# A change to a kernel

A Trainium2 kernel in Tile for eight cores. Each change is traced through the code before it is run; then its result is given, and at the end why.

## The inputs

From the reference program:

~~~python
kernel_name = 'mk_flamingo_gated_d2_seqx_r4_b24d50'
~~~

The reference program's inputs, by name, type and shape, before any split over the cores:

~~~text
x: bfloat16 [8, 112, 1024]
ctx_4096: bfloat16 [8, 375, 1024]
g_xattn: bfloat16 [2]
g_ffn: bfloat16 [2]
L0_xattn_Wq: bfloat16 [1024, 4096]
L0_xattn_Wk: bfloat16 [1024, 1024]
L0_xattn_Wv: bfloat16 [1024, 1024]
L0_xattn_Wo: bfloat16 [4096, 1024]
L0_xattn_q_norm_w: bfloat16 [128]
L0_xattn_k_norm_w: bfloat16 [128]
L0_ffn_weight: bfloat16 [1024, 1024]
L1_xattn_Wq: bfloat16 [1536, 1024]
L1_xattn_Wk: bfloat16 [384, 1024]
L1_xattn_Wv: bfloat16 [384, 1024]
L1_xattn_Wo: bfloat16 [1024, 1536]
L1_ffn_A: bfloat16 [8, 16, 1024]
L1_ffn_B: bfloat16 [8, 1024, 16]
L1_ffn_Wr: bfloat16 [8, 1024]
L1_ffn_br: bfloat16 [8]
~~~

## The kernel

This version passes the check below.

~~~python
import concourse.bass as bass
from concourse import mybir
from concourse.kernels.custom_comms.operand import get_peer_info
from concourse.libnrt import ArmIdentity
from concourse.masks import make_identity
AF = mybir.ActivationFunctionType
ALU = mybir.AluOpType
AX = mybir.AxisListType
BF = mybir.dt.bfloat16
F32 = mybir.dt.float32
L0 = 16
X0 = 128
NQ = 112
NC_ = 375
NKV = NQ + NC_
D = 1024
G0 = 8
HD1 = 96
def input_shard_spec():
    b = ("core_a", "core_b", "hbm")
    return {"x": (b, None, None), "ctx_4096": (b, None, None)}
def _bcast_rows(ap, parts, n, offset=0):
    return bass.AP(tensor=ap.tensor, offset=ap.offset + offset, ap=[[0, parts], [1, n]])
def kernel(tc, ins, outs):
    nc = tc.nc
    x = ins["x"][0]
    ctx = ins["ctx_4096"][0]
    out = outs[0]
    v, s, t, gp, sp = nc.vector, nc.scalar, nc.tensor, nc.gpsimd, nc.sync
    with tc.sbuf_pool(name="const", bufs=1) as cp, \
         tc.sbuf_pool(name="w", bufs=1) as wp, \
         tc.sbuf_pool(name="act", bufs=1) as ap_, \
         tc.sbuf_pool(name="ring", bufs=2) as rp, \
         tc.psum_pool(name="ps", bufs=1) as pp:
        def psum(tag, bufs, shape=(128, 512), dt=F32, name=None):
            return pp.tile(list(shape), dt, tag=tag, bufs=bufs, name=name or tag)
        sched = tc.manual_schedule(engines={mybir.EngineType.PE, mybir.EngineType.DVE, mybir.EngineType.SP, mybir.EngineType.Pool, mybir.EngineType.Activation})
        sched.__enter__()
        sync_dep = mybir.DependencyInfo(mybir.DependencyClass.Sync, mybir.DependencyReason.DATA)
        wq_hist = []
        def wload(out_, in_, lag=3):
            d = gp.dma_start(out=out_, in_=in_)
            if len(wq_hist) >= lag:
                tc.add_manual_dep(d.ins, wq_hist[-lag].ins.name, sync_dep, reason="bound the queued weight traffic")
            if not wq_hist:
                tc.add_manual_dep(d.ins, x_load.ins.name, sync_dep, reason="the context goes first")
            wq_hist.append(d)
        RB = 12
        def wtile(shape, name, dt=BF):
            return wp.tile(shape, dt, tag="w0", bufs=RB, name=name)
        xT = ap_.tile([128, 8, NQ], BF, name="xT")
        hT = ap_.tile([128, 8, 512], BF, name="hT")
        xin = ap_.tile([128, 4, D], BF, tag="kvB", name="xin")
        crows = [128, 128, NC_ - 256]
        sp.dma_start(out=xin[:, 0:2, :], in_=ctx[0:256, :].rearrange("(j p) d -> p j d", p=128))
        x_load = sp.dma_start(out=xin[0:NQ, 3, :], in_=x[:, :])
        ident = cp.tile([128, 128], BF, name="ident")
        make_identity(nc, ident[:])
        g4 = cp.tile([128, 4], BF, name="g4")
        s.dma_start(out=g4[:, 0:2], in_=_bcast_rows(ins["g_xattn"][:], 128, 2))
        s.dma_start(out=g4[:, 2:4], in_=_bcast_rows(ins["g_ffn"][:], 128, 2))
        qkw = cp.tile([128, 2], BF, name="qkw")
        brb = cp.tile([NQ, 8], BF, name="brb")
        wr = cp.tile([8, D], BF, name="wr")
        wk_src = ins["L0_xattn_Wk"].rearrange("(k p) n -> p k n", p=128)
        wk0 = []
        for c in range(2):
            w_ = wtile([128, 8, 512], "wk0")
            for e in range(2):
                if (c, e) == (0, 0):
                    sp.dma_start(out=w_[:, :, 0:256], in_=wk_src[:, :, 0:256])
                    sp.dma_start(out=xin[0:crows[2], 2, :], in_=ctx[256:NC_, :])
                else:
                    wload(w_[:, :, 256 * e:256 * e + 256], wk_src[:, :, 512 * c + 256 * e:512 * c + 256 * e + 256], lag=8)
            wk0.append(w_)
            if c == 0:
                gp.dma_start(out=qkw[:, 0:1], in_=ins["L0_xattn_q_norm_w"][:].rearrange("(p o) -> p o", o=1))
                gp.dma_start(out=qkw[:, 1:2], in_=ins["L0_xattn_k_norm_w"][:].rearrange("(p o) -> p o", o=1))
        wq_src = ins["L0_xattn_Wq"].rearrange("(k p) n -> p k n", p=128)
        wo_src = ins["L0_xattn_Wo"].rearrange("(c p) n -> p c n", p=128)
        wqs, wos = {}, {}
        def load_wq(g):
            wq = wqs[g] = wtile([128, 8, 512], "wq")
            for e in range(2):
                wload(wq[:, :, 256 * e:256 * e + 256], wq_src[:, :, 512 * g + 256 * e:512 * g + 256 * e + 256])
        def load_wo(g):
            wo = wos[g] = wtile([128, 4, D], "wo")
            for e in range(2):
                wload(wo[:, 2 * e:2 * e + 2, :], wo_src[:, 4 * g + 2 * e:4 * g + 2 * e + 2, :])
        load_wq(0)
        wv0 = []
        wv_src = ins["L0_xattn_Wv"].rearrange("(k p) n -> p k n", p=128)
        for c in range(2):
            w_ = wtile([128, 8, 512], "wv0")
            for e in range(2):
                wload(w_[:, :, 256 * e:256 * e + 256], wv_src[:, :, 512 * c + 256 * e:512 * c + 256 * e + 256])
            wv0.append(w_)
            if c == 0:
                load_wq(1)
                load_wo(0)
        ones_mean = cp.tile([128, 128], BF, name="ones_mean")
        v.memset(ones_mean[:], 1.0 / D)
        ones = cp.tile([128, 128], BF, name="ones")
        v.memset(ones[:], 1.0)
        eps = cp.tile([128, 3], F32, name="eps")
        v.memset(eps[:, 0:1], 1e-5)
        v.memset(eps[:, 1:2], 1e-6)
        v.memset(eps[:, 2:3], 128.0 * 1e-6)
        tg = cp.tile([128, 4], F32, name="tg")
        s.activation(out=tg[:], in_=g4[:], func=AF.Tanh)
        s.preload_act_table_set("natural_log_exp_and_others")
        tg16 = cp.tile([128, 1], F32, name="tg16")
        wqk = cp.tile([128, 1], F32, name="wqk")
        P = [cp.tile([NQ, 4, 512], BF, name=f"P{i}") for i in range(3)]
        for p_ in P:
            v.memset(p_[:, :, 0:L0], 0.0)
            v.memset(p_[:, :, L0 + NKV:512], 0.0)
        v.memset(hT[:, :, 0:L0], 0.0)
        h1 = ap_.tile([128, 8, 128], BF, name="h1")
        v.memset(h1[:, :, 0:L0], 0.0)
        class LayerNorm:
            def mean(self, src, tag, xc=None, sq=None):
                mp = psum(tag, 1, name="mp")
                for k in range(8):
                    t.matmul(mp[:, 0:NQ], ones_mean[:], src[:, k, :], start=k == 0, stop=k == 7)
                self.xc = xc if xc is not None else rp.tile([128, 8, NQ], BF, tag="xc", bufs=1, name="xc")[:]
                for i in (0, 4):
                    v.tensor_tensor(out=self.xc[:, i:i + 4, :], in0=src[:, i:i + 4, :], in1=mp[:, 0:NQ].unsqueeze(1).broadcast_to([128, 4, NQ]), op=ALU.subtract)
                self.sq = sq if sq is not None else rp.tile([128, 8, NQ], BF, tag="sq", bufs=1, name="sq")[:]
                for i in (0, 4):
                    s.activation(out=self.sq[:, i:i + 4, :], in_=self.xc[:, i:i + 4, :], func=AF.Square)
            def var(self, tag):
                vp = psum(tag, 1, name="vp")
                for k in range(8):
                    t.matmul(vp[:, 0:NQ], ones_mean[:], self.sq[:, k, :], start=k == 0, stop=k == 7)
                lnv = rp.tile([128, NQ], F32, tag="lnv", bufs=1, name="lnv")
                s.activation(out=lnv[:], in_=vp[:, 0:NQ], func=AF.Ln, bias=eps[:, 0:1])
                self.rstd = rp.tile([128, NQ], F32, tag="rstd", bufs=1, name="rstd")
                s.activation(out=self.rstd[:], in_=lnv[:], func=AF.Exp, scale=-0.5)
            def normed(self, dst):
                v.tensor_tensor(out=dst, in0=self.xc, in1=self.rstd[:].unsqueeze(1).broadcast_to([128, 8, NQ]), op=ALU.mult)
        filler = []
        def fill(ns):
            while filler and ns > 0:
                cost, fn = filler.pop(0)
                fn()
                ns -= cost
        KT = ap_.tile([128, 8, 512], BF, tag="kvA", name="KT")
        V0 = ap_.tile([128, 4, D], BF, tag="kvB", name="V0")
        kps, ksqs = {}, {}
        def k_ctx(h, lo=0, hi=NC_):
            if lo == 0:
                kps[h] = psum("sc", 3, name="kp") if h % 5 < 3 else psum("o", 2, name="kp")
            for k in range(8):
                t.matmul(kps[h][:, NQ + lo:NQ + hi], wk0[h // 4][:, k, 128 * (h % 4):128 * (h % 4) + 128], hT[:, k, X0 + lo:X0 + hi], start=k == 0, stop=k == 7)
        def k_lat(h):
            kp = kps[h]
            for k in range(8):
                t.matmul(kp[:, 0:NQ], wk0[h // 4][:, k, 128 * (h % 4):128 * (h % 4) + 128], hT[:, k, L0:X0], start=k == 0, stop=k == 7)
            ksq = ksqs[h] = rp.tile([128, NKV], BF, tag="ksq", name="ksq")
            s.activation(out=ksq[:], in_=kp[:, 0:NKV], func=AF.Square)
        def k_norm(h):
            kp = kps[h]
            ss = psum(("q", "av")[h % 2], 1, name="ss")
            t.matmul(ss[:, 0:NKV], ones[:], ksqs[h][:], start=True, stop=True)
            rk = rp.tile([128, NKV], F32, tag="rk", name="rk")
            s.activation(out=rk[:], in_=ss[:, 0:NKV], func=AF.Ln, scale=1.0 / 128.0, bias=eps[:, 1:2])
            s.activation(out=rk[:], in_=rk[:], func=AF.Exp, scale=-0.5)
            v.scalar_tensor_tensor(out=KT[:, h, 0:NKV], in0=kp[:, 0:NKV], scalar=wqk[:], in1=rk[:], op0=ALU.mult, op1=ALU.mult)
        def queue_proj(cost, mm, evac, tag="fl", bufs=1):
            box = []
            def step(k):
                if k == 0:
                    box.append(psum(tag, bufs, name="flp"))
                mm(box[0], k)
                if k == 7:
                    evac(box[0])
            for k in range(8):
                filler.append((cost, lambda k=k: step(k)))
        tok = lambda j: slice(128 * j, min(128 * j + 128, L0 + NKV))
        rows_of = lambda j: min(128, L0 + NKV - 128 * j)
        def q_v0(j, c, tag, bufs):
            rows = rows_of(j)
            def mm(p_, k):
                t.matmul(p_[0:rows, :], hT[:, k, tok(j)], wv0[c][:, k, :], start=k == 0, stop=k == 7)
            def evac(p_):
                if c == 0 and j < 2:
                    v.tensor_copy(out=V0[0:rows, j, 0:512], in_=p_[0:rows, :])
                else:
                    s.copy(out=V0[0:rows, j, 512 * c:512 * c + 512], in_=p_[0:rows, :])
            queue_proj(263, mm, evac, tag, bufs)
        QTs, rqs, PTs = {}, {}, {}
        last_turn = [None]
        qps, qsqs, smx, ATs = {}, {}, {}, {}
        def q_proj(g, half):
            wq = wqs[g]
            if half == 0:
                qps[g] = psum("q", 1, name="qp")
            qp = qps[g]
            for h in (2 * half, 2 * half + 1):
                for k in range(8):
                    t.matmul(qp[:, NQ * h:NQ * h + NQ], wq[:, k, 128 * h:128 * h + 128], hT[:, k, L0:X0], start=k == 0, stop=k == 7)
            if half == 1:
                qsq = qsqs[g] = rp.tile([128, 4 * NQ], BF, tag="qsq", name="qsq")
                s.activation(out=qsq[:], in_=qp[:, 0:4 * NQ], func=AF.Square)
                QT = QTs[g] = rp.tile([128, 4 * NQ], BF, tag="QT", name="QT")
                v.tensor_copy(out=QT[:], in_=qp[:, 0:4 * NQ])
        def q_norm(g):
            qsq = qsqs[g]
            qn = psum("av", 1, name="qn")
            for h in range(4):
                t.matmul(qn[0:NQ, h:h + 1], qsq[:, NQ * h:NQ * h + NQ], ones[:, 0:1], start=True, stop=True)
            lnq = rp.tile([NQ, 4], F32, tag="lnq", name="lnq")
            s.activation(out=lnq[:], in_=qn[0:NQ, 0:4], func=AF.Ln, bias=eps[0:NQ, 2:3])
            rq = rqs[g] = rp.tile([NQ, 4], F32, tag="rq", name="rq")
            s.activation(out=rq[:], in_=lnq[:], func=AF.Exp, scale=-0.5)
        def sm_tiles(key):
            smx[key] = [rp.tile([NQ, 4], F32, tag=n, name=n) for n in ("mx", "nb", "sm", "ri")]
        keys = slice(L0, L0 + NKV)
        def score0(g, h):
            if h == 0:
                sm_tiles(g)
            mx, nb, sm, ri = smx[g]
            Pt, sca = P[g % 3], rqs[g][:, h:h + 1]
            sc = psum("sc", 3, name="sc")
            t.matmul(sc[0:NQ, 0:NKV], QTs[g][:, NQ * h:NQ * h + NQ], KT[:, g, 0:NKV], start=True, stop=True)
            v.tensor_reduce(out=mx[:, h:h + 1], in_=sc[0:NQ, 0:NKV], op=ALU.max, axis=AX.X)
            v.tensor_scalar(out=nb[:, h:h + 1], in0=mx[:, h:h + 1], scalar1=sca, scalar2=-1.0, op0=ALU.mult, op1=ALU.mult)
            s.activation(out=Pt[:, h, keys], in_=sc[0:NQ, 0:NKV], func=AF.Exp, bias=nb[:, h:h + 1], scale=sca, accum_out=sm[:, h:h + 1])
        def norm0(g, h):
            _, _, sm, ri = smx[g]
            Pt = P[g % 3]
            v.reciprocal(out=ri[:, h:h + 1], in_=sm[:, h:h + 1])
            v.tensor_scalar(out=Pt[:, h, keys], in0=Pt[:, h, keys], scalar1=ri[:, h:h + 1], scalar2=None, op0=ALU.mult)
            n = 2 if g >= G0 - 2 else 4
            if h % n == n - 1:
                if h < 4 - n or n == 4:
                    PTs[g] = rp.tile([128, 16, NQ], BF, tag="PT", bufs=2, name="PT")
                last_turn[0] = sp.dma_start_transpose(out=PTs[g][:, 4 * (h + 1 - n):4 * (h + 1), :], in_=Pt[:, h + 1 - n:h + 1, :].rearrange("p h c -> p (h c)"))
                if (g, h) == (G0 - 2, 3):
                    last_wf()
        def attend(g):
            PTv = PTs[g][:].rearrange("p (h j) q -> p j h q", j=4)
            av = psum("av", 1, name="av")
            for j in range(4):
                rows = rows_of(j)
                t.matmul(av[:, 0:4 * NQ].rearrange("p (h q) -> p h q", h=4), V0[0:rows, j, 128 * g:128 * g + 128], PTv[0:rows, j], start=j == 0, stop=j == 3)
            AT = ATs[g] = rp.tile([128, 4 * NQ], BF, tag="AT", name="AT")
            s.copy(out=AT[:], in_=av[:, 0:4 * NQ])
        def o_mm(g, h, n):
            o_ = (oA, oB)[n // 4]
            t.matmul(o_[:, NQ * (n % 4):NQ * (n % 4) + NQ], wos[g][:, h, 128 * n:128 * n + 128], ATs[g][:, NQ * h:NQ * h + NQ],
                     start=(g == 0 and h == 0 and n % 4 == 0), stop=(g == G0 - 1 and h == 3), skip_group_check=True)
        def o_proj(g, half):
            for h in (2 * half, 2 * half + 1):
                for n in range(8):
                    o_mm(g, h, n)
        LAG = 2
        wa = wp.tile([128, 8, 144], BF, name="wa")
        wk1 = wp.tile([128, 8, 384], BF, name="wk1")
        wv1 = wp.tile([128, 8, 384], BF, name="wv1")
        load_wo(1)
        for w_, nm in ((wk1, "Wk"), (wv1, "Wv")):
            d = sp.dma_start_transpose(out=w_[:], in_=ins["L1_xattn_" + nm][:, :])
            tc.add_manual_dep(d.ins, wq_hist[-3].ins.name, sync_dep, reason="the first layer's weights go first")
        for g in range(2, G0):
            load_wq(g)
            load_wo(g)
        wf = []
        wf_src = ins["L0_ffn_weight"].rearrange("(k p) n -> p k n", p=128)
        for c in range(2):
            w_ = wtile([128, 8, 512], "wf")
            for e in range(2 - c):
                wload(w_[:, :, 256 * e:256 * e + 256], wf_src[:, :, 512 * c + 256 * e:512 * c + 256 * e + 256])
            wf.append(w_)
        def last_wf():
            wload(wf[1][:, :, 256:512], wf_src[:, :, 768:1024])
            tc.add_manual_dep(wq_hist[-1].ins, last_turn[0].ins.name, sync_dep, reason="behind the attention's transposes")
            gp.dma_start(out=brb[:], in_=_bcast_rows(ins["L1_ffn_br"][:], NQ, 8))
            gp.dma_start(out=wr[:], in_=ins["L1_ffn_Wr"][:, :])
        wq1 = []
        def load_q1():
            c = len(wq1)
            wq1.append(wtile([128, 8, 384], "wq1"))
            sp.dma_start_transpose(out=wq1[c][:], in_=ins["L1_xattn_Wq"][384 * c:384 * c + 384, :])
        KT1 = ap_.tile([HD1, 4, NKV], BF, name="KT1")
        V1 = ap_.tile([128, 4, 384], BF, name="V1")
        def q_k1(c, tag="fl", bufs=1):
            def mm(p_, k):
                t.matmul(p_[:, 0:NC_], wk1[:, k, 128 * c:128 * c + 128], hT[:, k, X0:L0 + NKV], start=k == 0, stop=k == 7)
            def evac(p_):
                i = 0
                while i < 4:
                    n = 4 * c + i
                    h, to = divmod(n, 3)
                    size = 1
                    while i + size < 4 and to + size < 3 and (i, to) in ((0, 0), (2, 0)) and size < (4, 2)[i // 2]:
                        size += 1
                    s.copy(out=KT1[32 * to:32 * to + 32 * size, h, NQ:NKV], in_=p_[32 * i:32 * i + 32 * size, 0:NC_])
                    i += size
            queue_proj(193, mm, evac, tag, bufs)
        def q_v1(j, tag="fl", bufs=1):
            rows = rows_of(j)
            def mm(p_, k):
                t.matmul(p_[0:rows, 0:384], hT[:, k, tok(j)], wv1[:, k, :], start=k == 0, stop=k == 7)
            def evac(p_):
                s.copy(out=V1[0:rows, j, :], in_=p_[0:rows, 0:384])
            queue_proj(198, mm, evac, tag, bufs)
        for j in range(4):
            q_v0(j, 0, *(("fl", 1) if j in (0, 3) else ("o", 2)))
        for j in range(4):
            q_v0(j, 1, *(("fl", 1) if j else ("o", 2)))
        def turn_in(j, rows, dst, tag):
            tp = psum(tag, 1, shape=(128, 8, 128), dt=BF, name="tin")
            for k in range(8):
                t.transpose(tp[:, k, 0:rows], xin[0:rows, j, 128 * k:128 * k + 128], ident[0:rows, 0:rows])
            v.tensor_copy(out=dst, in_=tp[:, :, 0:rows])
        ln0 = LayerNorm()
        place = lambda j: hT[:, :, X0 + 128 * j:X0 + 128 * j + crows[j]]
        turn_in(0, 128, place(0), "fl")
        turn_in(1, 128, place(1), "av")
        turn_in(3, NQ, xT[:], "fl")
        k_ctx(0, 0, 256)
        ln0.mean(xT, "q")
        turn_in(2, crows[2], place(2), "av")
        k_ctx(1, 0, 256)
        k_ctx(0, 256)
        k_ctx(1, 256)
        ln0.var("q")
        ln0.normed(hT[:, :, L0:X0])
        k_ctx(2)
        k_ctx(3)
        v.tensor_tensor(out=wqk[:], in0=qkw[:, 0:1], in1=qkw[:, 1:2], op=ALU.mult)
        v.tensor_scalar(out=tg16[:], in0=tg[:, 3:4], scalar1=16.0, scalar2=None, op0=ALU.mult)
        for h in range(8):
            k_lat(h)
            if h > 0:
                k_norm(h - 1)
            if 0 < h < 5:
                k_ctx(h + 3)
            if h > 4:
                fill(800)
        k_norm(7)
        q_proj(0, 0)
        q_proj(0, 1)
        fill(1050)
        q_norm(0)
        budget = {0: (1050, 1050, 1050), 1: (1050, 1050, 1050), 6: (772, 772, 0), 7: (0, 772, 0)}
        for g in range(G0):
            if g == 6:
                q_v1(1)
                q_v1(2)
                q_v1(3, "sc", 3)
                q_k1(0)
                q_k1(1, "sc", 3)
                q_k1(2, "sc", 3)
            score0(g, 0)
            if g == G0 - 1:
                fill(772)
                attend(g - LAG)
            score0(g, 1)
            norm0(g, 0)
            fill(budget.get(g, (1050, 1050, 0))[0])
            if g < G0 - 1:
                q_proj(g + 1, 0)
            if LAG <= g < G0 - 1:
                attend(g - LAG)
            score0(g, 2)
            norm0(g, 1)
            if g < G0 - 1:
                q_proj(g + 1, 1)
            fill(budget.get(g, (1050, 1050, 0))[1])
            score0(g, 3)
            norm0(g, 2)
            if g == LAG:
                oA = psum("o", 2, name="oA")
                oB = psum("o", 2, name="oB")
            if g >= LAG:
                o_proj(g - LAG, 0)
            fill(budget.get(g, (0, 0, 0))[2])
            if g < G0 - 1:
                q_norm(g + 1)
            norm0(g, 3)
            if g >= LAG:
                o_proj(g - LAG, 1)
        fill(4 * 198)
        attend(G0 - 2)
        fill(4 * 198)
        o_proj(G0 - 2, 0)
        o_proj(G0 - 2, 1)
        fill(6 * 193)
        attend(G0 - 1)
        fill(4 * 193)
        for p in range(2):
            for h in range(4):
                for n in range(4 * p, 4 * p + 4):
                    o_mm(G0 - 1, h, n)
        ws = rp.tile([128, 2, 8], F32, name="ws")
        wm = rp.tile([128, 8], BF, name="wm")
        junk = rp.tile([128, 8, NQ], BF, tag="sq", bufs=1, name="junk")
        def row_sums(eng, c, k):
            if eng is s:
                s.activation(out=junk[:].rearrange("p k q -> p (k q)")[:, 0:512], in_=wf[c][:, k, :], func=AF.Copy, accum_out=ws[:, c, k:k + 1])
            else:
                v.tensor_reduce(out=ws[:, c, k:k + 1], in_=wf[c][:, k, :], op=ALU.add, axis=AX.X)
        for k in range(10):
            row_sums(v, k // 8, k % 8)
        for k in range(2, 6):
            row_sums(s, 1, k)
        for _ in range(4):
            load_q1()
        wo1 = []
        for c in range(3):
            w_ = wtile([128, 4, D], "wo1")
            d_wo = sp.dma_start_transpose(out=w_[:], in_=ins["L1_xattn_Wo"][:, 512 * c:512 * c + 512])
            wo1.append(w_)
        sp.dma_start_transpose(out=wa[:, :, 0:128], in_=ins["L1_ffn_A"].rearrange("h r d -> (h r) d"))
        x1b = ap_.tile([128, 8, NQ], BF, name="x1b")
        x1f = ap_.tile([128, 8, NQ], F32, name="x1f")
        x2f = ap_.tile([128, 8, NQ], F32, name="x2f")
        halves = lambda a, b: [(p_[:, 0:4 * NQ].rearrange("p (n q) -> p n q", n=4), slice(4 * i, 4 * i + 4)) for i, p_ in enumerate((a, b))]
        for pv, sl in halves(oA, oB):
            v.scalar_tensor_tensor(out=x1b[:, sl, :], in0=pv, scalar=tg[:, 0:1], in1=xT[:, sl, :], op0=ALU.mult, op1=ALU.add)
        wrp = psum("av", 1, shape=(128, 8, 8), dt=BF, name="wrp")
        for k in range(8):
            t.transpose(wrp[:, k, :], wr[:, 128 * k:128 * k + 128], ident[0:8, 0:8])
        fill(400)
        l1 = LayerNorm()
        l1.mean(x1b, "q")
        v.tensor_copy(out=wa[:, :, 128:136], in_=wrp[:])
        for k in range(6, 8):
            row_sums(v, 1, k)
        v.tensor_tensor(out=ws[:, 0, :], in0=ws[:, 0, :], in1=ws[:, 1, :], op=ALU.add)
        v.tensor_scalar(out=wm[:], in0=ws[:, 0, :], scalar1=1.0 / D, scalar2=None, op0=ALU.mult)
        fill(570)
        wb = wp.tile([128, D], BF, name="wb")
        fA, fB, fC = [psum("sc", 3, name=n) for n in ("fA", "fB", "fC")]
        f_parts = [(fA, 0, 4), (fB, 4, 6), (fC, 6, 8)]
        def ffn0(n, ks):
            f_, lo_, _ = f_parts[0 if n < 4 else 1 if n < 6 else 2]
            i = n - lo_
            for k in ks:
                t.matmul(f_[:, NQ * i:NQ * i + NQ], wf[n // 4][:, k, 128 * (n % 4):128 * (n % 4) + 128], l1.xc[:, k, :],
                         start=(k == 0 and i == 0), stop=k == 7, skip_group_check=True)
        lo4, hi4 = range(4), range(4, 8)
        for n in range(4):
            ffn0(n, lo4)
        l1.var("q")
        rs = rp.tile([128, NQ], F32, name="rs")
        v.tensor_scalar(out=rs[:], in0=l1.rstd[:], scalar1=tg[:, 2:3], scalar2=None, op0=ALU.mult)
        for n in range(4):
            ffn0(n, hi4)
        fm = psum("av", 1, name="fm")
        for k in range(8):
            t.matmul(fm[:, 0:NQ], wm[:, k:k + 1].broadcast_to([128, 128]), l1.xc[:, k, :], start=k == 0, stop=k == 7)
        rsfm = rp.tile([128, NQ], BF, name="rsfm")
        v.tensor_tensor(out=rsfm[:], in0=fm[:, 0:NQ], in1=rs[:], op=ALU.mult)
        xe = rp.tile([128, 8, NQ], BF, tag="sq", bufs=1, name="xe")
        for i in (0, 4):
            v.tensor_tensor(out=xe[:, i:i + 4, :], in0=l1.xc[:, i:i + 4, :], in1=rsfm[:].unsqueeze(1).broadcast_to([128, 4, NQ]), op=ALU.subtract)
        for n in range(4, 8):
            ffn0(n, range(8))
        sq2 = wtile([128, 8, 128], "sq2")
        gp.memset(sq2[:, :, 0:L0], 0.0)
        l2 = LayerNorm()
        l2.xc, l2.sq = h1[:, :, L0:X0], sq2[:, :, L0:X0]
        for p_, lo_, hi_ in f_parts:
            sl = slice(lo_, hi_)
            v.tensor_tensor(out=x2f[:, sl, :], in0=p_[:, 0:NQ * (hi_ - lo_)].rearrange("p (n q) -> p n q", q=NQ), in1=rs[:].unsqueeze(1).broadcast_to([128, hi_ - lo_, NQ]), op=ALU.mult)
            v.tensor_tensor(out=l2.xc[:, sl, :], in0=x2f[:, sl, :], in1=xe[:, sl, :], op=ALU.add)
            s.activation(out=l2.sq[:, sl, :], in_=l2.xc[:, sl, :], func=AF.Square)
        for pv, sl in halves(oA, oB):
            v.scalar_tensor_tensor(out=x1f[:, sl, :], in0=pv, scalar=tg[:, 0:1], in1=xT[:, sl, :], op0=ALU.mult, op1=ALU.add)
            gp.tensor_tensor(out=x2f[:, sl, :], in0=x2f[:, sl, :], in1=x1f[:, sl, :], op=ALU.add)
        fill(400)
        wac = wp.tile([128, 8, 138], BF, name="wac")
        bl = wp.tile([128, 8, 8, 16], BF, name="bl")
        for c in range(8):
            d = gp.dma_start(out=bl[:, c], in_=ins["L1_ffn_B"][:, 128 * c:128 * c + 128, :].rearrange("h o r -> o h r"))
            if c == 0:
                tc.add_manual_dep(d.ins, d_wo.ins.name, sync_dep, reason="behind the attention's transposes")
        gp.memset(wac[:, :, 136:137], 1.0 / D)
        gp.memset(wac[:, :, 137:138], -1.0 / D)
        ca = rp.tile([128, NKV], F32, tag="rk", name="ca")
        def centre_a():
            csp = psum("sc", 3, name="csp")
            for k in range(8):
                t.matmul(csp[:, 0:136], ones_mean[:], wa[:, k, 0:136], start=k == 0, stop=k == 7)
            s.copy(out=ca[:, 0:136], in_=csp[:, 0:136])
            gp.tensor_tensor(out=wac[:, :, 0:136], in0=wa[:, :, 0:136], in1=ca[:, 0:136].unsqueeze(1).broadcast_to([128, 8, 136]), op=ALU.subtract)
        def turn_b():
            wbp = psum("sc", 3, shape=(128, 1024), dt=BF, name="wbp")
            for c in range(8):
                t.transpose(wbp[:, 128 * c:128 * c + 128], bl[:, c].rearrange("p h r -> p (h r)"), ident[:])
            return lambda: s.activation(out=wb[:], in_=wbp[:], func=AF.Copy, scale=tg16[:])
        q1ps = {}
        def q1_proj(g, hs, ks=range(8)):
            if hs[0] == 0 and ks[0] == 0:
                q1ps[g] = psum(("fl", "q")[g % 2], 1, name="qp1")
            qp = q1ps[g]
            for h in hs:
                for k in ks:
                    t.matmul(qp[0:HD1, NQ * h:NQ * h + NQ], wq1[g][:, k, HD1 * h:HD1 * h + HD1], l2.xc[:, k, :],
                             start=(k == 0 and h == 0), stop=k == 7, skip_group_check=True)
        def q1_scale(g):
            QT = QTs[8 + g] = rp.tile([128, 4 * NQ], BF, tag="QT", name="QT1")
            v.tensor_tensor(out=QT[0:HD1, :].rearrange("p (h q) -> p h q", h=4), in0=q1ps[g][0:HD1, 0:4 * NQ].rearrange("p (h q) -> p h q", h=4),
                            in1=rs1[0:HD1, :].unsqueeze(1).broadcast_to([HD1, 4, NQ]), op=ALU.mult)
        k1ps = {}
        def k1_lat(h, ks=range(8)):
            if ks[0] == 0:
                k1ps[h] = psum("av", 1, name="kp1l")
            kp = k1ps[h]
            for k in ks:
                t.matmul(kp[0:HD1, 0:NQ], wk1[:, k, HD1 * h:HD1 * h + HD1], l2.xc[:, k, :], start=k == 0, stop=k == 7)
        def k1_scale(h):
            v.tensor_tensor(out=KT1[:, h, 0:NQ], in0=k1ps[h][0:HD1, 0:NQ], in1=l2.rstd[0:HD1, :], op=ALU.mult)
        def gated_inverse(g):
            ri = smx[8 + g][3]
            v.reciprocal(out=ri[:], in_=smx[8 + g][2][:])
            v.tensor_scalar(out=ri[:], in0=ri[:], scalar1=tg[0:NQ, 1:2], scalar2=None, op0=ALU.mult)
        def score1(g, h):
            if h == 0:
                sm_tiles(8 + g)
                PTs[8 + g] = rp.tile([128, 16, NQ], BF, tag="PT", bufs=2, name="PT1")
            mx, nb, sm, ri = smx[8 + g]
            Pt = P[g % 3]
            i = 4 * g + h
            sc = psum("sc", 3, name="sc1") if i % 5 < 3 else psum("o", 2, name="sc1")
            t.matmul(sc[0:NQ, 0:NKV], QTs[8 + g][0:HD1, NQ * h:NQ * h + NQ], KT1[:, g, :], start=True, stop=True)
            v.tensor_reduce(out=nb[:, h:h + 1], in_=sc[0:NQ, 0:NKV], op=ALU.max, axis=AX.X, negate=True)
            s.activation(out=Pt[:, h, keys], in_=sc[0:NQ, 0:NKV], func=AF.Exp, bias=nb[:, h:h + 1], accum_out=sm[:, h:h + 1])
            if h == 1 and g > 0:
                gated_inverse(g - 1)
            if h % 2 == 1:
                sp.dma_start_transpose(out=PTs[8 + g][:, 4 * h - 4:4 * h + 4, :], in_=Pt[:, h - 1:h + 1, :].rearrange("p h c -> p (h c)"))
        A1 = ap_.tile([128, 12, NQ], BF, name="A1")
        ats, avs = {}, {}
        def attend1(g, hs=(0, 1, 2, 3)):
            PT = PTs[8 + g]
            if hs[0] == 0:
                avs[g] = psum("av", 1, name="av1")
            av = avs[g]
            for h in hs:
                for j in range(4):
                    rows = rows_of(j)
                    t.matmul(av[0:NQ, HD1 * h:HD1 * h + HD1], PT[0:rows, 4 * h + j, :], V1[0:rows, j, HD1 * g:HD1 * g + HD1], start=j == 0, stop=j == 3)
            if hs[-1] == 3:
                ri, sm = smx[8 + g][3], smx[8 + g][2]
                if g == 3:
                    gated_inverse(g)
                at = ats[g] = rp.tile([NQ, 384], BF, tag="at", name="at")
                v.tensor_tensor(out=at[:].rearrange("p (h d) -> p h d", h=4), in0=av[0:NQ, 0:384].rearrange("p (h d) -> p h d", h=4),
                                in1=ri[:].unsqueeze(2).broadcast_to([NQ, 4, HD1]), op=ALU.mult)
        def turn1(g):
            tp = psum(("fl", "q")[g % 2], 1, shape=(128, 3, NQ), dt=BF, name="atp")
            for c in range(3):
                t.transpose(tp[:, c, :], ats[g][:, 128 * c:128 * c + 128], ident[0:NQ, 0:NQ])
            s.copy(out=A1[:, 3 * g:3 * g + 3, :], in_=tp[:])
        rs1 = rp.tile([128, NQ], F32, name="rs1")
        k1_lat(0, lo4)
        q1_proj(0, (0, 1, 2, 3), lo4)
        for ks in ((4, 5), (6, 7)):
            k1_lat(0, ks)
            q1_proj(0, (0, 1, 2, 3), ks)
        l2.var("q")
        vc = psum("o", 2, name="vc")
        for k in range(8):
            t.matmul(vc[:, 0:1], sq2[:, k, :], ones_mean[:, 0:1], start=k == 0, stop=k == 7)
        rv = rp.tile([128, 1], F32, name="rv")
        s.activation(out=rv[:], in_=vc[:, 0:1], func=AF.Ln, bias=eps[:, 0:1])
        s.activation(out=rv[:], in_=rv[:], func=AF.Exp, scale=-0.5)
        v.tensor_scalar(out=rs1[:], in0=l2.rstd[:], scalar1=float(HD1) ** -0.5, scalar2=None, op0=ALU.mult)
        fill(10000)
        k1_scale(0)
        q1_scale(0)
        q1_proj(1, (0, 1))
        k1_lat(1)
        k1_scale(1)
        score1(0, 0)
        q1_proj(1, (2,))
        score1(0, 1)
        q1_proj(1, (3,))
        score1(0, 2)
        q1_scale(1)
        k1_lat(2)
        k1_scale(2)
        score1(0, 3)
        q1_proj(2, (0,))
        score1(1, 0)
        q1_proj(2, (1,))
        score1(1, 1)
        q1_proj(2, (2,))
        score1(1, 2)
        q1_proj(2, (3,))
        q1_scale(2)
        k1_lat(3)
        k1_scale(3)
        score1(1, 3)
        q1_proj(3, (0,))
        score1(2, 0)
        q1_proj(3, (1,))
        score1(2, 1)
        q1_proj(3, (2, 3))
        q1_scale(3)
        vp = psum("av", 1, name="vp1l")
        for k in range(8):
            t.matmul(vp[:, 0:384], h1[:, k, :], wv1[:, k, :], start=k == 0, stop=k == 7)
        s.activation(out=V1[:, 0, :], in_=vp[:, 0:384], func=AF.Copy, scale=rv[:])
        o1ps = {}
        def o1(g, ns):
            for n in ns:
                b_ = 2 if n > 5 else n // 4
                if o1ps.get(b_) is None:
                    o1ps[b_] = psum("sc", 3, name="o1") if b_ == 2 else psum("o", 2, name="o1")
                for k in range(3 * g, 3 * g + 3):
                    t.matmul(o1ps[b_][:, NQ * (n % 4):NQ * (n % 4) + NQ], wo1[k // 4][:, k % 4, 128 * n:128 * n + 128], A1[:, k, :],
                             start=(k == 0 and n in (0, 4, 6)), stop=k == 11, skip_group_check=True)
        x3T = wtile([128, 8, NQ], "x3T")
        sq3 = wtile([128, 8, NQ], "sq3")
        def x3_part(lo_, hi_):
            p_ = o1ps[2 if lo_ > 5 else lo_ // 4][:, NQ * (lo_ % 4):NQ * (lo_ % 4) + NQ * (hi_ - lo_)].rearrange("p (n q) -> p n q", q=NQ)
            v.tensor_tensor(out=x3T[:, lo_:hi_, :], in0=p_, in1=x2f[:, lo_:hi_, :], op=ALU.add)
            s.activation(out=sq3[:, lo_:hi_, :], in_=x3T[:, lo_:hi_, :], func=AF.Square)
        score1(2, 2)
        score1(2, 3)
        score1(3, 0)
        attend1(0)
        score1(3, 1)
        score1(3, 2)
        centre_a()
        turn1(0)
        attend1(1)
        score1(3, 3)
        o1(0, range(4))
        turn1(1)
        o1(0, range(4, 8))
        attend1(2)
        o1(1, range(4))
        turn1(2)
        o1(1, range(4, 6))
        attend1(3)
        o1(2, range(4))
        turn1(3)
        turn_b()()
        o1(1, range(6, 8))
        o1(2, range(4, 6))
        o1(3, range(4))
        x3_part(0, 4)
        o1(2, range(6, 8))
        o1(3, range(4, 6))
        x3_part(4, 6)
        o1(3, range(6, 8))
        x3_part(6, 8)
        lo = psum("av", 1, name="lo")
        e2 = psum("q", 1, name="e2")
        for k in range(8):
            t.matmul(lo[0:NQ, 0:138], x3T[:, k, :], wac[:, k, :], start=k == 0, stop=k == 7)
        for k in range(8):
            t.matmul(e2[0:NQ, 0:1], sq3[:, k, :], ones_mean[:, 0:1], start=k == 0, stop=k == 7)
        ops = [psum("sc", 3, name="rows") for _ in range(2)]
        for k in range(8):
            t.matmul(ops[k // 4][0:NQ, 128 * (k % 4):128 * (k % 4) + 128], x3T[:, k, :], ident[:], start=k % 4 == 0, stop=False, skip_group_check=True)
        mq = rp.tile([NQ, 2], F32, name="mq")
        v.tensor_copy(out=mq[:], in_=lo[0:NQ, 136:138])
        v.tensor_tensor(out=mq[:, 0:1], in0=mq[:, 0:1], in1=mq[:, 1:2], op=ALU.mult)
        r3 = rp.tile([NQ, 1], F32, name="r3")
        v.tensor_scalar(out=r3[:], in0=e2[0:NQ, 0:1], scalar1=mq[:, 0:1], scalar2=0.0, op0=ALU.add, op1=ALU.max)
        s.activation(out=r3[:], in_=r3[:], func=AF.Ln, bias=eps[0:NQ, 0:1])
        s.activation(out=r3[:], in_=r3[:], func=AF.Exp, scale=-0.5)
        lg = rp.tile([NQ, 8], F32, name="lg")
        v.scalar_tensor_tensor(out=lg[:], in0=lo[0:NQ, 128:136], scalar=r3[:], in1=brb[:], op0=ALU.mult, op1=ALU.add)
        lm = rp.tile([NQ, 1], F32, name="lm")
        v.tensor_reduce(out=lm[:], in_=lg[:], op=ALU.max, axis=AX.X, negate=True)
        lr = rp.tile([128, NKV], F32, tag="rk", name="lr")[0:NQ, 0:128].rearrange("p (h r) -> p h r", h=8)
        s.activation(out=lr, in_=lo[0:NQ, 0:128].rearrange("p (h r) -> p h r", h=8), func=AF.Copy, scale=r3[:])
        le = rp.tile([NQ, 8], F32, name="le")
        ls = rp.tile([NQ, 1], F32, name="ls")
        s.activation(out=le[:], in_=lg[:], func=AF.Exp, bias=lm[:], accum_out=ls[:])
        li = rp.tile([NQ, 1], F32, name="li")
        v.reciprocal(out=li[:], in_=ls[:])
        lw = rp.tile([NQ, 8, 16], BF, name="lw")
        v.scalar_tensor_tensor(out=lw[:], in0=lr, scalar=li[:], in1=le[:].unsqueeze(2).broadcast_to([NQ, 8, 16]), op0=ALU.mult, op1=ALU.mult)
        lt = psum("fl", 1, shape=(128, NQ), dt=BF, name="lt")
        t.transpose(lt[:], lw[:].rearrange("p h r -> p (h r)"), ident[0:NQ, 0:NQ])
        lT = rp.tile([128, NQ], BF, name="lT")
        v.tensor_copy(out=lT[:], in_=lt[:])
        res = [wtile([NQ, 512], f"res{c}") for c in range(2)]
        every = [ap_.tile([NQ, 8, 512], BF, tag=("kvA", "kvB")[c], name=f"every{c}") for c in range(2)]
        for c in range(2):
            t.matmul(ops[c][0:NQ, :], lT[:], wb[:, 512 * c:512 * c + 512], start=False, stop=True, skip_group_check=True)
            s.copy(out=res[c][:, 0:256], in_=ops[c][0:NQ, 0:256])
            v.tensor_copy(out=res[c][:, 256:512], in_=ops[c][0:NQ, 256:512])
        sched.__exit__(None, None, None)
        with tc.collective(replica_groups=[list(range(8))], shared_outs=[e[:] for e in every], sems=2) as cc:
            for arm in tc.SwitchCoreId([mybir.EngineType.Pool, mybir.EngineType.SP, mybir.EngineType.Activation], n=128):
                r = arm.logical % 8
                chip = {a.logical % 8: a.pa for k in range(8) for a in [ArmIdentity(int(arm) // 8 * 8 + k, n=128)]}
                if r == 0:
                    arrivals = sum(get_peer_info(chip[i], arm.pa).peer_dma_mask.bit_count() for i in range(1, 8))
                    cc.wait_entry_barrier(synchronizes=[])
                    for c in range(2):
                        sp.dma_start(out=out[0, :, 512 * c:512 * c + 512], in_=res[c][:])
                    for c in range(2):
                        cc.wait_inc(cc.sems[c], arrivals, acquire=[every[c][:]])
                    for c in range(2):
                        sl = slice(512 * c, 512 * c + 512)
                        for i in (1, 4):
                            n = slice(i, min(i + 4, 8) if i == 4 else 4)
                            (sp, s)[c].dma_start(out=out[n, :, sl].rearrange("r p f -> p r f"), in_=every[c][:, n, :])
                else:
                    peer = get_peer_info(arm.pa, chip[0])
                    for c in range(2):
                        cc.remote_dma(every[c][:, r, :], res[c][:], remote_sem=cc.sems[c], pid=peer.peer_pid,
                                      routing_id=peer.peer_routing_id, dma_engine_mask=peer.peer_dma_mask)
~~~

## The check

Each version is built for the chip and then run in the instruction-level simulator with its race detector on. The run must end, and the outputs must be finite and agree with the reference within bounds. A version can fail by a data race, a semaphore race, a deadlock, NaN or inf, wrong values, a read of memory that it has not written, or a refusal by the build. The simulator fills memory that was never written with NaN and refuses most reads of bytes that still belong to an earlier tile. Tile gives a tile its slot at its first write; tiles of one tag take their slots in the order in which the code first writes them, while other ready work may be reordered; a deadlock over slots is found when the kernel is built.

## Change 1, to the kernel above

~~~diff
--- before.py
+++ after.py
@@ -215,7 +215,7 @@
             rq = rqs[g] = rp.tile([NQ, 4], F32, tag="rq", name="rq")
             s.activation(out=rq[:], in_=lnq[:], func=AF.Exp, scale=-0.5)
         def sm_tiles(key):
-            smx[key] = [rp.tile([NQ, 4], F32, tag=n, name=n) for n in ("mx", "nb", "sm", "ri")]
+            smx[key] = [rp.tile([NQ, 4], F32, tag=n, bufs=3, name=n) for n in ("mx", "nb", "sm", "ri")]
         keys = slice(L0, L0 + NKV)
         def score0(g, h):
             if h == 0:
@@ -571,40 +571,44 @@
         s.activation(out=rv[:], in_=vc[:, 0:1], func=AF.Ln, bias=eps[:, 0:1])
         s.activation(out=rv[:], in_=rv[:], func=AF.Exp, scale=-0.5)
         v.tensor_scalar(out=rs1[:], in0=l2.rstd[:], scalar1=float(HD1) ** -0.5, scalar2=None, op0=ALU.mult)
-        fill(10000)
+        fill(400)
         k1_scale(0)
         q1_scale(0)
         q1_proj(1, (0, 1))
+        score1(0, 0)
+        fill(10000)
+        score1(0, 1)
         k1_lat(1)
         k1_scale(1)
-        score1(0, 0)
         q1_proj(1, (2,))
-        score1(0, 1)
+        score1(0, 2)
         q1_proj(1, (3,))
-        score1(0, 2)
         q1_scale(1)
+        score1(0, 3)
         k1_lat(2)
         k1_scale(2)
-        score1(0, 3)
+        score1(1, 0)
         q1_proj(2, (0,))
-        score1(1, 0)
+        score1(1, 1)
         q1_proj(2, (1,))
-        score1(1, 1)
-        q1_proj(2, (2,))
         score1(1, 2)
-        q1_proj(2, (3,))
+        q1_proj(2, (2, 3))
         q1_scale(2)
+        score1(1, 3)
         k1_lat(3)
         k1_scale(3)
-        score1(1, 3)
+        score1(2, 0)
         q1_proj(3, (0,))
-        score1(2, 0)
+        score1(2, 1)
         q1_proj(3, (1,))
-        score1(2, 1)
+        score1(2, 2)
         q1_proj(3, (2, 3))
         q1_scale(3)
+        score1(2, 3)
         vp = psum("av", 1, name="vp1l")
         for k in range(8):
+            if k == 4:
+                score1(3, 0)
             t.matmul(vp[:, 0:384], h1[:, k, :], wv1[:, k, :], start=k == 0, stop=k == 7)
         s.activation(out=V1[:, 0, :], in_=vp[:, 0:384], func=AF.Copy, scale=rv[:])
         o1ps = {}
@@ -622,11 +626,8 @@
             p_ = o1ps[2 if lo_ > 5 else lo_ // 4][:, NQ * (lo_ % 4):NQ * (lo_ % 4) + NQ * (hi_ - lo_)].rearrange("p (n q) -> p n q", q=NQ)
             v.tensor_tensor(out=x3T[:, lo_:hi_, :], in0=p_, in1=x2f[:, lo_:hi_, :], op=ALU.add)
             s.activation(out=sq3[:, lo_:hi_, :], in_=x3T[:, lo_:hi_, :], func=AF.Square)
-        score1(2, 2)
-        score1(2, 3)
-        score1(3, 0)
+        score1(3, 1)
         attend1(0)
-        score1(3, 1)
         score1(3, 2)
         centre_a()
         turn1(0)
~~~

### Trace

1. The diff by hunk.
   - `sm_tiles`: tags "mx", "nb", "sm", "ri" go from 2 to 3 slots.
   - `fill(10000)` splits into `fill(400)`, then `fill(10000)` after `score1(0, 0)`. This touches the filler steps and their PSUM tags.
   - Scores move relative to `k1_lat`, `k1_scale`, `q1_proj` and `q1_scale`; `q1_proj(2, ...)` merges heads 2 and 3. This touches tags "av", "fl", "q", "sc", "o", "QT" and KT1.
   - `score1(2, 2)` and `score1(2, 3)` move before `vp1l`; `score1(3, 0)` moves into its loop at k=4.
   - `score1(3, 1)` moves before `attend1(0)`. This touches "PT", "ri", "sm" and P[0].

2. Space. Const is 15328 bytes: P 12288, wr 2048, three 128-wide squares 768, smalls 224. The w pool is 98304+2304+6144+6144+2048+2208+2048 = 119200. Act is 47040. Ring is about 28736, with PT 7168, qsq/QT/AT 5376 and rk 3904. The sum is 210304 bytes against about 208 KiB. The growth is four slots of 32 bytes, giving 210432. It fits, narrowly.

3. Which filler steps remain at the new `fill(400)`? The 64 `q_v0` steps go 12+4+12+12+8+8+8, so the queue is empty after g=4. At g=6, 48 steps enter. Fills take 4+4, 4+4, 4, 4, 6, 4 = 34. Then `fill(400)` takes 3 (193·3=579), `fill(570)` 3 and `fill(400)` 3, reaching 43. The new `fill(400)` reaches 46 and `fill(10000)` runs 47 and 48. All five belong to `q_k1(2, "sc", 3)`, opened at step 41; none takes "fl", which `q1ps[0]` holds.

4. Does `score1(0, 0)` read KT1 columns not yet written? Head 0 is n=0..2 from chunk 0, finished at step 32; its latent columns come from `k1_scale(0)` just before. Chunk 2 covers n=8..11, hence heads 2 and 3. Its evacuation is issued at step 48, before `score1(2, 0)`. Head 1 uses n=3..5, finished at step 40. Every context column has a writer first.

5. Latents and queries. `k1_scale(1)` and `q1_scale(1)` precede `score1(1, 0)`; `k1_scale(2)` and `q1_scale(2)` precede `score1(2, 0)`; `k1_scale(3)` and `q1_scale(3)` precede `score1(3, 0)`. QT has two slots: QT for key 10 reuses key 8, last read by `score1(0, 3)`, already issued; key 11 reuses key 9, last read by `score1(1, 3)`, also earlier. No writer waits on a later score.

6. PSUM. "sc" has three slots: open k1(2), then scores 0, 1, 2. Score 2 may wait for the evacuation, but step 48 and its ScalarE copies precede it, and the copies wait only on score 0's exp, which needs no later PE work. "o" carries vc, then scores 3, 4, 8, 9, 13, 14, each freed by max and exp. "fl" passes from q1ps[0] to q1ps[2] after `q1_scale(0)`; "q" from 1 to 3 after `q1_scale(1)`. "av" goes through four `k1_lat` tiles, each scaled before the next.

7. Does `score1(3, 0)` inside the vp accumulation disturb it? vp is in the "av" bank and the score in "sc". The Trainium skill's PSUM page confines a `first_mm` clear to the output's own bank, so vp's partial sum survives.

8. `score1(3, 1)` now calls `gated_inverse(2)` before `attend1(0)`. ri of key 8 is still unread by `attend1(0)`'s multiply, later on VectorE. With two slots, ri 8 and 9 would fill them and VectorE would wait on itself. With three, ri 10 has its own slot. ri 11 is written in `attend1(3)`, after key 8's reader. sm 11, first written in `score1(3, 0)`, needs sm 8, read in `score1(1, 1)`. This closes through the `bufs=3` line.

9. PT has two slots. The transpose in `score1(2, 1)` waits for `attend1(0)`, and that of `score1(3, 1)` for `attend1(1)`; both sit on SP. Does PE reach `attend1(0)` regardless? It needs the g=0 transposes, ahead on SP, and V1 from a ScalarE activation behind exp(3,0). That exp writes P[0], waiting only for those same g=0 transposes. gated_inverse(2) needs sm of g=2, whose exps write P[2], independent of the blocked transposes. No cycle forms.

10. `q1_proj(2, (2, 3))` writes the same columns with the same start flags; key 10's tile was opened by head 0. No operand changes engine or memory.

11. The riskiest new access is ri of key 10 before `attend1(0)`, closed by the third slot. SBUF is the remaining tightness, with about 2.5 KB spare. The forecast is a pass.

Verdict before the run: it passes the check (chance of passing: 91 in 100).

### Result

The version passed the check.

## Why change 1 passed

A near version deadlocked:

~~~text
concourse.bass_interp.DeadlockException: Deadlock detected!
Tile ri_2036 (needed by I-2118, InstReciprocal from kernel.py::520) is waiting for a slot of tag 'ri' (without tag= or offset=, a tile's tag is its name) of pool 'ring' (bufs=2); all of that tag's slots are held by ri_1899, ri_1966.
Tile PT1_2102 (needed by I-2120, InstDmaTransposeAnt from kernel.py::536) is waiting for a slot of tag 'PT' of pool 'ring' (bufs=2); all of that tag's slots are held by PT1_1967, PT1_2037.
If the tiles on a line above must be live at the same time, raise bufs= for their tag or give some of them another tag.
[cut]
~~~

From that version to this one:

~~~diff
--- before.py
+++ after.py
@@ -216,5 +216,5 @@
             s.activation(out=rq[:], in_=lnq[:], func=AF.Exp, scale=-0.5)
         def sm_tiles(key):
-            smx[key] = [rp.tile([NQ, 4], F32, tag=n, name=n) for n in ("mx", "nb", "sm", "ri")]
+            smx[key] = [rp.tile([NQ, 4], F32, tag=n, bufs=3, name=n) for n in ("mx", "nb", "sm", "ri")]
         keys = slice(L0, L0 + NKV)
         def score0(g, h):
~~~

Rule, from the code and the message: with every engine under `tc.manual_schedule`, a first write must not wait for a slot whose last reader stands later on the same engine.

The tightest place is `score1(3, 1)`, now ahead of `attend1(0)`. Its `if h == 1 and g > 0: gated_inverse(g - 1)` makes the VectorE `reciprocal` that first writes key 10's `ri`. Key 8's `ri` is last read by the multiply in `attend1(0)`, and key 9's by the one in `attend1(1)`. Both multiplies are VectorE instructions behind the reciprocal.

With two slots the reciprocal waits for a reader queued behind it. The near run says so: `ri_2036`, needed by the InstReciprocal, waits while `ri_1899` and `ri_1966` hold both slots. By order these are likely keys 10, 8 and 9. The `PT` line likely follows: key 11's transpose needs key 9's tile, which `attend1(1)` releases, and `attend1(1)` needs the single "av" slot that the stalled multiply still reads.

`bufs=3` gives key 10 its own slot, and key 11's `ri` is written only in `attend1(3)`, after key 8's reader. In the kernel before the change two slots sufficed because `attend1(0)` preceded `score1(3, 1)`. Tile finds this cycle while building, so nothing reaches a chip.

The trace in hindsight. The forecast was right. Step 8 decided it: it found `gated_inverse(2)` ahead of `attend1(0)`, saw that two `ri` slots would leave VectorE waiting on itself, and closed it with the third slot, which is what the near run shows. Step 9 correctly found that the waiting PT transposes on SP close no cycle by themselves. Recounted: 210304 bytes rising by 4 × 32 to 210432 of about 208 KiB; 43, 46 and 48 filler steps; the `sc` and `o` rotation. The pass settles the doubts over SBUF space and over slots of PT, QT, "sc", "o", "fl" and "av" for the build and simulator; a chip was not run.

To carry over. When scores are issued further ahead of the attention that consumes their statistics under a manual schedule, count for each small tag how many tiles are first written before the oldest one's last reader on the same in-order engine, and compare that with the tag's slots.
